# A change to a kernel

A Trainium2 kernel in raw Bass for eight cores. Each change is traced through the code before it is run; then its result is given, and at the end why.

## The inputs

From the reference program:

~~~python
kernel_name = 'mk_sandwich_d1_jaxref_1024_ee0b01'
def setup_inputs(seed: int = 0):
    np.random.seed(seed)
    _w = jnp.asarray
    def _L0_attn_setup():
        import jax, jax.numpy as jnp
        import numpy as np
        DIM = 1024
        def _circ_conv(x, key):
            D = x.shape[-1]
            return jnp.fft.irfft(jnp.fft.rfft(x, axis=-1) * jnp.fft.rfft(key), n=D, axis=-1)
        def _circ_corr(x, key):
            D = x.shape[-1]
            return jnp.fft.irfft(jnp.fft.rfft(x, axis=-1) * jnp.conj(jnp.fft.rfft(key)), n=D, axis=-1)
        key = jax.random.key(seed)
        k0, k1, k2 = jax.random.split(key, 3)
        B, T, D = (4, 2048, DIM)
        x = jax.random.normal(k0, (B, T, D), dtype=jnp.float32)
        bind_key = jax.random.normal(k1, (D,), dtype=jnp.float32) * 0.02
        unbind_key = jax.random.normal(k2, (D,), dtype=jnp.float32) * 0.02
        gate = jnp.ones((1,), dtype=jnp.float32)
        decay = jnp.asarray(0.9, dtype=jnp.float32)
        return {'x': x, 'bind_key': bind_key, 'unbind_key': unbind_key, 'gate': gate, 'decay': decay}
    _L0_attn_in = _L0_attn_setup()
    def _L0_ffn_setup():
        import jax, jax.numpy as jnp
        import numpy as np
        DIM = 1024
        HIDDEN = 3072
        SCALE = 1.0 / 127.0
        def _dequant(w_int, dtype):
            return w_int.astype(dtype) * jnp.asarray(SCALE, dtype)
        key = jax.random.key(seed)
        k_x, k_g, k_u, k_d = jax.random.split(key, 4)
        x = jax.random.normal(k_x, (4, 2048, DIM), dtype=jnp.float32)
        w_gate = jax.random.randint(k_g, (HIDDEN, DIM), -127, 128, dtype=jnp.int32)
        w_up = jax.random.randint(k_u, (HIDDEN, DIM), -127, 128, dtype=jnp.int32)
        w_down = jax.random.randint(k_d, (DIM, HIDDEN), -127, 128, dtype=jnp.int32)
        return {'x': x, 'w_gate': w_gate, 'w_up': w_up, 'w_down': w_down}
    _L0_ffn_in = _L0_ffn_setup()
    _d = {
        "L0_attn_x": _L0_attn_in["x"],
        "L0_attn_bind_key": _L0_attn_in["bind_key"],
        "L0_attn_unbind_key": _L0_attn_in["unbind_key"],
        "L0_attn_gate": _L0_attn_in["gate"],
        "L0_attn_decay": _L0_attn_in["decay"],
        "L0_ffn_w_gate": _L0_ffn_in["w_gate"],
        "L0_ffn_w_up": _L0_ffn_in["w_up"],
        "L0_ffn_w_down": _L0_ffn_in["w_down"],
    }
    _x0 = _d["L0_attn_x"]
    _d["L0_attn_x"] = jax.random.normal(jax.random.fold_in(jax.random.key(seed), 1), (8, 2048, 1024), dtype=_x0.dtype)
    del _x0
    return _d
~~~

## The kernel

This version passes the check below. Parts that the changes do not touch are left out, as marked.

~~~python
import itertools
import numpy as np
from contextlib import ExitStack
import concourse.bass as bass
import concourse.mybir as mybir
from concourse.bass_utils import run_bass_kernel_spmd
F32 = mybir.dt.float32
F16 = mybir.dt.float16
BF16 = mybir.dt.bfloat16
I32 = mybir.dt.int32
AF = mybir.ActivationFunctionType
ALU = mybir.AluOpType
TN = 16
ND = 8
NH = 24
NSLOT = 4
EPS = 1e-5
INV_D = 1.0 / 1024.0
INV127 = 1.0 / 127.0
UPS = INV127 * INV127
SLOTS = [(e, c) for c in range(2) for e in range(NSLOT)] + [(e, c) for e in range(NSLOT, 16) for c in range(2)]
UP_END = {e: max(n for n, (f, c) in enumerate(SLOTS) if f == e) for e in range(16)}
SCAN = {16 + 24 * (ch - 2) + d: (ch, d) for ch in (2, 3) for d in range(ND)}
RETR = {25 + 24 * (t // 4 - 2) + 4 * (t % 4) - (t == 15): t for t in range(8, 16)}
X1 = {s + 2: t for s, t in RETR.items()}
LN2 = {s + 3: t for s, t in RETR.items()}
STAT = {16 + 2 * i: 12 + i for i in range(4)}
# ... lines 28 to 36 stand in the diff
        self.sem, self.step, self.at, self.n, self.counting = sem, step, at, 0, counting
    def up(self, *item):
        self.n += self.step
        self.at[item] = self.n
        return self.sem, self.step
    def __getitem__(self, item):
        item = item if isinstance(item, tuple) else (item,)
        return self.sem, self.at.get(item, self.step) if self.counting else self.at[item]
def build_nc():
    at = {}
    program(at, True)
    return program(at, False)
def wslot(e):
    return e % 4 if e < 12 else e % 3
def wprev(e):
    return max((f for f in range(e) if wslot(f) == wslot(e)), default=None)
def program(at, counting):
    nc = bass.Bass("TRN2", target_bir_lowering=False)
    xin = nc.dram_tensor("xin", [TN, 128, 1024], F32, kind="ExternalInput")
    hki = nc.dram_tensor("hki", [128, 789], F32, kind="ExternalInput")
# ... lines 57 to 71 left out
    def sbuf(name, cols, dt, nbytes, off=None):
        if off is None:
            off = top[0]
            top[0] += (nbytes + 31) // 32 * 32
        return nc.alloc_sbuf_tensor_at(name, [128, cols], dt, offset=off), off
# ... lines 77 to 83 left out
    HOFF = [h0 + 2048 * e for e in range(NH)]
# ... lines 85 to 110 left out
    MA, TA, MB, TB, GF = col("ma"), col("ta"), col("mb"), col("tb"), col("gf")
    assert top[0] <= 229368, top[0]
    LF, _ = sbuf("lf", 512, F32, 2048, HOFF[0])
    CST, _ = sbuf("cst", 256, F16, 512, HOFF[1])
    CSE, _ = sbuf("cse", 384, F16, 768, HOFF[1] + 512)
    HKF, _ = sbuf("hkf", 789, F32, 3156, HOFF[2])
    WARM, _ = sbuf("warm", 512, BF16, 1024, HOFF[5])
    HK, _ = sbuf("hk", 789, BF16, 1578, HOFF[8])
    CSP, _ = sbuf("csp", 512, F16, 1024, HOFF[9])
    WGU.append(sbuf("wgu3", 2048, F16, 4096, HOFF[12])[0])
    XH = [[sbuf(f"xh{c}_{i}", 1024, F16, 2048, HOFF[b + i])[0] for i in range(4)] for c, b in enumerate((20, 12, 20, 20))]
    ZT = [sbuf(f"zt{c}", 4096, BF16, 8192, HOFF[b])[0] for c, b in enumerate((16, 8, 16, 16))]
    XT = [sbuf(f"xt{i}", 1024, F16, 2048, HOFF[14 + i])[0] for i in range(2)]
# ... lines 124 to 127 left out
    JNK = [sbuf(f"jnk{i}", 1024, BF16, 2048, HOFF[6 + i])[0] for i in range(2)]
    JNK.append(sbuf("jnk2", 1024, BF16, 2048, X2SOFF)[0])
    X2S1, _ = sbuf("x2s1", 1024, F16, 2048, HOFF[4])
    X2S2 = [sbuf(f"x2s2{i}", 1024, F16, 2048, WDOFF + 5 * 8192 + 2048 * i)[0] for i in range(2)]
    X2N, _ = sbuf("x2n", 8192, F16, 16384, XOFF[8])
    WP = [[sbuf(f"wp{i}{j}", 2048, F16, 4096, o)[0] for j, o in enumerate(oo)]
          for i, oo in enumerate(((XOFF[0], XOFF[1]), (XOFF[2], XOFF[3]), (XOFF[7], HOFF[22])))]
    WPH, _ = sbuf("wph", 8192, F16, 16384, HOFF[16])
    WS = [[sbuf(f"ws{i}{j}", 1536, F16, 3072, XOFF[4] + 6144 * i + 3072 * j)[0] for j in range(2)] for i in range(2)]
    HALL1, _ = sbuf("hall1", 22 * 1024, F16, 22 * 2048, HOFF[0])
    HTOP, _ = sbuf("htop", 2 * 1024, F16, 2 * 2048, XOFF[2])
    WA = [[sbuf(f"wa{k}{j}", 2048, F16, 4096, o)[0] for j, o in enumerate(oo)]
          for k, oo in ((8, (WDOFF + 4 * 8192, WDOFF + 4 * 8192 + 4096)), (9, (HOFF[20], WOFF[1])),
                        (10, (XOFF[7], HOFF[22])), (11, (WOFF[2], WOFF[0])))]
    TA_ = [sbuf(f"ta{i}", 2048, F16, 4096, XOFF[i])[0] for i in range(4)]
    TS = (dict(zip((5, 6, 7, 4), ((TA_[0], 512, 0), (TA_[1], 512, 0), (TA_[2], 512, 0), (TA_[3], 512, 0)))),
          dict(zip((5, 6, 7, 4), (None, (WGU[0], 512, 0), (WGU[1], 512, 0), (WGU[2], 512, 0)))))
    U2 = [sbuf(f"u2{j}", 512, F32, 2048, o)[0] for j, o in enumerate((GOFF, VOFF[0]))]
    U3 = [sbuf(f"u3{j}", 512, F32, 2048, o)[0] for j, o in enumerate((X2SOFF, VOFF[1]))]
    SILP = SIL + [sbuf(f"silp{i}", 512, F16, 1024, VOFF[1] + 2048 + 1024 * i)[0] for i in range(2)]
    TW1, _ = sbuf("tw1", 6144, F16, 12288, XOFF[12])
    X2TOFF = HOFF[0] - 16384
    TW2 = [sbuf(f"tw2{q}", 2048, F16, 4096, o)[0] for q, o in enumerate((XOFF[15], GOFF + 2048, X2TOFF))]
    TW4, _ = sbuf("tw4", 6144, F16, 12288, X2TOFF + 4096)
    SH = [[sbuf(f"sh{i}{j}", 1536, F16, 3072, o)[0] for j, o in enumerate(oo)]
          for i, oo in enumerate(((XOFF[7], XOFF[6] + 1024, WOFF[2]), (XOFF[0], XOFF[0] + 3072, XOFF[3]),
                                  (XOFF[4], XOFF[4] + 3072, XOFF[4] + 6144)))]
# ... lines 155 to 161 stand in the diff
    PT = ps("pt", 1024, F16)
    SR = [PA[:, 0:512], PA[:, 512:1024], PS[:], PC[:, 0:512], PC[:, 512:1024]]
    RP = [PB, PC]
    sca_in, cst_in, hk_in, cse_in, csp_in, idn_in = (dsig(n) for n in ("sca", "cst", "hk", "cse", "csp", "idn"))
    x_in = [dsig(f"xin{t}") for t in range(TN)]
    w_in = [dsig(f"wg{i}") for i in range(NSLOT)]
    wd_in = [dsig(f"wd{i}") for i in range(6)]
    wp_in = {(hf, s, j): dsig(f"wp{hf}{s}{j}") for hf in range(2) for s in range(3) for j in range(2)}
    spilled = [dsig(f"sp{t}") for t in range(TN)]
    x_back = [dsig(f"rl{t}") for t in range(TN)]
    stored = [dsig(f"st{t}") for t in range(TN)]
    stored_last = dsig("st11b")
    key_done, zf_done, scanned, retrieved, turned = (sig(n) for n in ("key", "zf", "scan", "retr", "turn"))
    gate_done, up_done, block_done, down_done, prod_done = (sig(n) for n in ("gate", "up", "block", "down", "prod"))
    v_const, bn_done, stat_done, zt_v, s8_done, v_half = (sig(n) for n in ("vconst", "bn", "stat", "ztv", "s8", "vhalf"))
    v_done, x1_done, x2t_v, folded, fold_strip = (sig(n) for n in ("v", "x1", "x2tv", "fold", "gfold"))
    h_done, token_sum, part_done, fin_done = (sig(n) for n in ("h", "tsum", "part", "fin"))
    down_sum, h_sum, c_done = (sig(n) for n in ("dsum", "hsum", "cdone"))
    a_const, xh_a, zt_a, sq_done, sqx_done, x2_done, x2t_a = (
# ... lines 181 to 190 left out
    PAIRS = ((8, 9, 10, 11), tuple(range(12)))
    PAIR_BANKS, pair_free, DB, db_free = [{}, {}], {}, [], {}
    ring = ["pc", "pc1", "ps", "pa0", "pa1", "pb0", "pb1"]
    last = {"pc": v_done[15, 1], "pc1": v_done[15, 1], "ps": zt_v[3, 5], "pa0": silu_done[30], "pa1": h_done[30],
            "pb0": silu_done[31], "pb1": h_done[31]}
    for hf in range(2):
        pair_free[hf, "start"] = dict(last)
        for k in PAIRS[hf]:
            a0, b0, c0, a1, c1, b1, spare = ring
            PAIR_BANKS[hf][k] = ((a0, b0, c0), (a1, b1, c1))
            pair_free[hf, k, b0], pair_free[hf, k, b1] = last[b0], last[b1]
            last.update({a0: silu_part[hf, k, 0], b0: silu_part[hf, k, 3], c0: part_done[hf, k, "c12", 0],
# ... lines 203 to 205 left out
        ring = [b1, a1, c1, spare, b0, c0, a0]
        DB.append([dict(a=spare, b=a1, c=b0), dict(a=a0, b=c0, c=b1), dict(a=c1, b=a1, c=spare), dict(a=b0, b=c0, c=a0, d=a1)])
        for j in range(4):
            for n in ("abc", "abcd")[j == 3]:
                db_free[hf, j, n] = last[DB[hf][j][n]]
            last.update({DB[hf][j]["a"]: y_done[8 * hf + j, 0], DB[hf][j]["b"]: y_done[8 * hf + 4 + j, 0],
                         DB[hf][j]["c"]: y_done[8 * hf + j, 1]})
    BK = {"pa0": PA[:, 0:512], "pa1": PA[:, 512:1024], "pb0": PB[:, 0:512], "pb1": PB[:, 512:1024],
          "pc": PC[:, 0:512], "pc1": PC[:, 512:1024], "ps": PS[:]}
    GU = ((PA, "pa0", "pa1"), (PB, "pb0", "pb1"))
    x2t3 = X2T[:].rearrange("p (d t) -> p d t", d=ND)
    pt3 = PT[:].rearrange("p (d t) -> p d t", d=ND)
    zt3 = ZT[0][:].rearrange("p (d t) -> p d t", d=ND)
    def x2_buf(t):
        return X2S2[t % 2] if t >= 8 else X2S1 if t % 2 else X2S
    def hcol(hf, f, col, n):
        ten, f = (HTOP, f - 22) if hf and f >= 22 else ((HALL, HALL1)[hf], f)
        return ten[:, 1024 * f + col:1024 * f + col + n]
    def x2n(c, d, i=None):
        if i is None:
            return X2N[:].rearrange("p (i c d t) -> p i c d t", c=2, d=ND, t=128)[:, :, c, d, :]
        o = 2048 * i + 1024 * c + 128 * d
        return X2N[:, o:o + 512].rearrange("p (d t) -> p d t", d=4)
    def tw(p, q):
        if p in (1, 2, 3, 7):
            row, c = {1: (0, 0), 2: (1, 0), 3: (1, 512), 7: (0, 512)}[p]
            return WD[:].rearrange("p (k r c) -> p k r c", r=2, c=1024)[:, 4 * q:4 * q + 4, row, c:c + 512]
# ... lines 233 to 244 stand in the diff
            if wait:
                e.wait_ge(*wait)
            for sg in range(4):
                i = e.matmul(bank[:, 128 * sg:512], XH[ch][sg][:, 128 * d:128 * d + 128], L[:, 0:512 - 128 * sg],
                             start=(sg == 0), stop=(sg == 3), skip_group_check=True)
            i.then_inc(*scanned.up(ch, d))
        def key_products(fc):
            if fc == 0:
                e.wait_ge(*v_const["hk"])
            for a in range(ND):
                i = e.matmul(PC[:, 512 * fc:512 * fc + 512], HK[:, 135 * fc + a:135 * fc + a + 128],
                             HK[:, 270 + a:270 + a + 512], start=(a == 0), stop=(a == ND - 1))
            i.then_inc(*key_done.up(fc))
        def scan_first():
            e.wait_ge(*v_const["l"])
            e.wait_ge(*xh_a[0])
            e.wait_ge(*xh_p[0])
            for d in range(ND):
                i = e.matmul(PA[:, 128 * d:128 * d + 128], XH[0][0][:, 128 * d:128 * d + 128], L[:, 0:128],
                             start=True, stop=True)
            i.then_inc(*zf_done.up())
        def scan_next(d, wait, first=False):
            if wait:
                e.wait_ge(*wait)
            if first:
                e.wait_ge(*a_const["l2"])
            for sg in range(4):
                if first and sg:
# ... lines 273 to 278 left out
        def retrieve(t, fc, wait=None):
# ... lines 280 to 283 left out
            for a in range(ND):
                if fc == 0 and t == 0 and a in (0, 4):
                    e.wait_ge(*(zt_v["first"] if a == 0 else zt_a["first"]))
# ... lines 287 to 305 left out
        def turn(t, *waits):
# ... lines 307 to 311 left out
            i.then_inc(*turned.up(t))
        def gate_up(n, half):
# ... lines 314 to 317 left out
            if n == 0 and half == 0:
                e.wait_ge(*x2t_a[0])
                e.wait_ge(*x2t_v[3])
            if n == 4 and half == 0:
                e.wait_ge(*x2t_v[6])
                e.wait_ge(*x2t_a[7])
# ... lines 324 to 341 left out
        scan_next(0, zt_v["first"], first=True)
        scan_next(2, None)
        scan_next(1, zt_a["first"])
# ... lines 345 to 368 left out
        turn(1, x2t_a[0])
# ... lines 370 to 389 left out
        for s in range(16, 64):
# ... lines 391 to 401 left out
            if s in RETR:
                retrieve_folded(RETR[s])
            if s in TURN:
                turn(TURN[s], x2t_a[TURN[s] - 1])
        def block(hf, k, m, p, key, first, last):
# ... lines 407 to 415 left out
            for d in range(4):
                w = S[:, col + 128 * d:col + 128 * d + 128] if raw is None else wcol(hf, k, raw[0], 1024 * m + raw[1] + 128 * d, 128)
                i = e.matmul(BK[key], w, moving(d), start=(first and d == 0), stop=(last and d == 3), skip_group_check=True)
# ... lines 419 to 459 left out
        def product(hf, j, p, key, first, last, lo=0, hi=512, ks=range(NH // 2)):
            for k in ks:
# ... lines 462 to 470 left out
                i = e.matmul(BK[key][:, 0:256] if lo else BK[key][:, 0:hi], w, tw(p, k // 4)[:, k % 4, lo:hi],
                             start=(first and k == 0), stop=(last and k == NH // 2 - 1), skip_group_check=True)
            if ks[-1] == NH // 2 - 1:
                i.then_inc(*prod_done.up(hf, j, p, lo))
        def p1(hf, j, ks=range(12)):
# ... lines 476 to 479 left out
        def p2(hf, j, ks=range(12)):
# ... lines 481 to 515 left out
        def down(hf):
            half = range(6), range(6, 12)
            p1(hf, 0); p1(hf, 1); p2(hf, 0); p5(hf, 0); p6(hf, 0); p2(hf, 1, half[0]); p7(hf, 0); p2(hf, 1, half[1]); p4(hf, 0); p3(hf, 0)
            p5(hf, 1); p6(hf, 1); p1(hf, 2); p7(hf, 1); p2(hf, 2); p4(hf, 1); p3(hf, 1)
            p5(hf, 2); p6(hf, 2); p1(hf, 3, half[0]); p7(hf, 2); p1(hf, 3, half[1]); p4(hf, 2); p3(hf, 2)
            p5(hf, 3); p6(hf, 3); p2(hf, 3, half[0]); p7(hf, 3); p2(hf, 3, half[1]); p4(hf, 3); p3(hf, 3)
        free.update(pc=v_done[15, 1], pc1=v_done[15, 1], ps=zt_v[3, 5],
                    pa0=silu_done[30], pa1=h_done[30], pb0=silu_done[31], pb1=h_done[31])
        for k in PAIRS[0]:
            pair(0, k)
            if k in (8, 9):
                turn(6 + k, x2t_a[5 + k])
        down(0)
# ... lines 529 to 531 left out
        down(1)
    def vector_program(e):
# ... lines 534 to 561 left out
        def x2t_out(t):
            e.wait_ge(*turned[t])
            e.tensor_copy(x2t3[:, :, 128 * t:128 * t + 128], pt3).then_inc(*x2t_v.up(t))
# ... lines 565 to 595 left out
        def token_sums(hf, i, last=False):
            def blk(r, c):
                return x2n(c, 4 * r, i) if hf else x2t3[:, 4 * r:4 * r + 4, 512 * c + 128 * i:512 * c + 128 * i + 128]
            def tv(p):
                if hf == 1 and p == 5:
                    return blk(0, 1)
                return TS[hf][p][0][:].rearrange("p (d t) -> p d t", d=4)[:, :, 128 * i:128 * i + 128]
            if last:
                e.tensor_tensor(tv(4), blk(1, 0), tv(6), ALU.subtract).then_inc(*token_sum.up(hf, i, 4))
                return
            e.tensor_tensor(tv(7), blk(1, 1), blk(0, 1), ALU.subtract).then_inc(*token_sum.up(hf, i, 1))
            e.wait_ge(*token_sum[hf, i, 1])
            e.tensor_tensor(tv(5), blk(0, 1), blk(0, 0), ALU.subtract).then_inc(*token_sum.up(hf, i, 2))
            e.wait_ge(*token_sum[hf, i, 2])
            e.tensor_tensor(tv(6), blk(1, 1), tv(5), ALU.subtract).then_inc(*token_sum.up(hf, i, 3))
            e.wait_ge(*token_sum[hf, i, 3])
            if hf == 0:
                e.tensor_tensor(tv(4), blk(1, 0), tv(6), ALU.subtract).then_inc(*token_sum.up(hf, i, 4))
# ... lines 614 to 622 left out
        e.tensor_copy(zt3[:, 0:4, 0:128], PA[:].rearrange("p (d t) -> p d t", d=ND)[:, 0:4, :]).then_inc(*zt_v.up("first"))
# ... lines 624 to 660 left out
        x2t_out(1)
# ... lines 662 to 665 left out
        x2t_out(2)
        x1_add(4)
        x2t_out(3)
# ... lines 669 to 674 left out
        x2t_out(4)
        h_out(0)
        x2t_out(5)
        x2t_out(6)
# ... lines 679 to 689 left out
        for s in range(16, 64):
# ... lines 691 to 702 left out
            if s in RETR:
                v_folded(RETR[s])
            if s in STAT:
                stats(STAT[s])
            if s in FOLD:
                fold(FOLD[s])
            if s in TSUM:
                if s == 41:
                    for t in range(4):
                        e.wait_ge(*spilled[t][0])
                token_sums(0, TSUM[s])
        def part(hf, k, name, m, dst, bank, src):
            e.tensor_tensor(dst, BK[bank], src[:], ALU.add).then_inc(*part_done.up(hf, k, name, m))
        def h_part(hf, k, i, r, c, src):
            e.wait_ge(*silu_part[hf, k, i])
            e.scalar_tensor_tensor(hcol(hf, 2 * k + r, 512 * c, 512), SILP[i][:], UPS, src,
                                   ALU.mult, ALU.mult).then_inc(*part_done.up(hf, k, "h", i))
        def pair(hf, k):
            (a0, b0, c0), (a1, b1, c1) = PAIR_BANKS[hf][k]
            e.wait_ge(*block_done[hf, k, 1, 2])
# ... lines 723 to 731 stand in the diff
            part(hf, k, "c22", 0, U3[0][:], c0, U3[0])
            e.wait_ge(*pair_copy[hf, k, "u3", 1])
            part(hf, k, "c22", 1, U3[1][:], c1, U3[1])
            e.wait_ge(*part_done[hf, k, "c22", 1])
            h_part(hf, k, 1, 1, 1, U3[1][:])
            e.wait_ge(*block_done[hf, k, 0, 3])
            part(hf, k, "c12", 0, U2[0][:], c0, U2[0])
            e.wait_ge(*block_done[hf, k, 1, 4])
            h_part(hf, k, 3, 1, 0, BK[b1])
            e.wait_ge(*block_done[hf, k, 1, 3])
            part(hf, k, "c12", 1, BK[c1], c1, U2[1])
            e.wait_ge(*part_done[hf, k, "c12", 1])
            h_part(hf, k, 2, 0, 1, BK[c1])
        def add_back(t, cols=((0, 1024),)):
            for i, (lo, hi) in enumerate(cols):
                e.wait_ge(*y_done[t, i if len(cols) > 1 else 1])
                if i == 0:
# ... lines 749 to 755 stand in the diff
        def down_weight_sums(p, q):
            if p == 5:
                for i in (2 * q, 2 * q + 1):
                    e.wait_ge(*wd_in[i][0])
                if q == 0:
                    for t in range(12, 16):
                        e.wait_ge(*x2_done[t])
                        e.wait_ge(*spilled[t][0])
                e.tensor_tensor(tw(5, q), tw(7, q), tw(1, q), ALU.subtract).then_inc(*down_sum.up(5, q))
            elif p == 6:
                e.wait_ge(*down_sum[5, q])
                if q == 1:
                    e.wait_ge(*turned[15])
                if q == 2:
                    e.wait_ge(*block_done[0, 11, 1, 3])
                e.tensor_tensor(tw(6, q), tw(3, q), tw(5, q), ALU.subtract).then_inc(*down_sum.up(6, q))
            elif p == 7:
                e.wait_ge(*down_sum[5, q])
                e.tensor_tensor(tw(7, q), tw(3, q), tw(7, q), ALU.subtract).then_inc(*down_sum.up(7, q))
# ... lines 775 to 778 left out
        def h_sums(hf, j, part, which):
            if part == 0:
                if hf:
                    src = HALL1[:].rearrange("p (k r c) -> p k r c", r=2, c=1024)
                else:
                    src = HALL[:].rearrange("p (k r c) -> p k r c", r=2, c=1024)[:, 0:11, :, :]
                a11, a12, a21, a22 = (src[:, :, r, c + 128 * j:c + 128 * j + 128] for c in (0, 512) for r in range(2))
                sums = [SH[hf * (1 + j % 2)][i][:, 0:1408].rearrange("p (k c) -> p k c", c=128) for i in range(3)]
                e.wait_ge(*part_done[hf, 10, "h", 2])
            else:
                a11, a12, a21, a22 = (hcol(hf, 22 + r, c + 128 * j, 128) for c in (0, 512) for r in range(2))
                sums = [SH[hf * (1 + j % 2)][i][:, 1408:1536] for i in range(3)]
                e.wait_ge(*part_done[hf, 11, "h", 2])
            for i in which:
                if i == 1:
                    if hf == 0:
                        e.wait_ge(*(prod_done[0, j - 1, 5, 0] if j else block_done[0, 10, 1, 3]))
                    else:
                        e.wait_ge(*(prod_done[1, j - 2, 3, 0] if j > 1 else block_done[1, 10 + j, 1, 3]))
                    e.tensor_tensor(sums[0], a21, a22, ALU.add).then_inc(*h_sum.up(hf, j, part, 1))
                elif i == 2:
                    e.wait_ge(*h_sum[hf, j, part, 1])
                    if hf == 0:
                        e.wait_ge(*(prod_done[0, j - 1, 6, 0] if j else block_done[0, 11, 1, 3]))
                    e.tensor_tensor(sums[1], sums[0], a11, ALU.subtract).then_inc(*h_sum.up(hf, j, part, 2))
                elif i == 3:
                    e.wait_ge(*h_sum[hf, j, part, 1])
                    e.tensor_tensor(a21, a11, a21, ALU.subtract).then_inc(*h_sum.up(hf, j, part, 3))
                else:
                    e.wait_ge(*h_sum[hf, j, part, 2])
                    if hf == 0:
                        e.wait_ge(*(prod_done[0, j - 1, 3, 0] if j else block_done[0, 11, 1, 3]))
                    e.tensor_tensor(sums[2], a12, sums[1], ALU.subtract).then_inc(*h_sum.up(hf, j, part, 4))
        def row_stats(hf, j, t, i, n, src):
            s = STA[:, 12 * j + (48 if t % 8 >= 4 else 0):][:, 0:6 * n]
            e.bn_stats(s[:, 6 * i:6 * i + 6], src).then_inc(*bn_done.up("y", t, i))
            if i == n - 1:
                e.wait_ge(*bn_done["y", t, i])
                e.bn_aggr(MV[:, 2 * t:2 * t + 2], s).then_inc(*stat_done.up("y", t))
        def tile_pair(hf, j):
# ... lines 819 to 827 stand in the diff
                row_stats(hf, 0, ta, 1, 4, a[:, 256:512])
            else:
                row_stats(hf, j, ta, 0, 2, a)
            e.wait_ge(*down_copy[hf, j, "u3"])
            e.tensor_tensor(U3[0][:], c, U3[0][:], ALU.add).then_inc(*c_done.up(hf, j, "c22"))
            e.wait_ge(*c_done[hf, j, "c22"])
            if last:
                d = BK[DB[hf][j]["d"]][:, 0:256]
                e.tensor_tensor(c[:, 0:256], c[:, 0:256], U2[0][:, 0:256], ALU.add).then_inc(*c_done.up(hf, j, "c", 0))
                e.wait_ge(*db_free[hf, j, "d"])
# ... lines 838 to 853 stand in the diff
                e.wait_ge(*prod_done[hf, j, 3, 256])
                row_stats(hf, 0, ta, 3, 4, d)
            else:
# ... lines 857 to 864 stand in the diff
            add_back(ta, ((0, 512), (512, 768), (768, 1024)) if last else ((0, 1024),))
        for k in PAIRS[0]:
            if k == 10:
                down_weight_sums(5, 0); down_weight_sums(6, 0)
            if k == 11:
                down_weight_sums(5, 1); down_weight_sums(6, 1)
                h_sums(0, 0, 0, (1, 3))
            pair(0, k)
        h_sums(0, 0, 1, (1,))
        h_sums(0, 0, 0, (2,))
        h_sums(0, 0, 1, (2, 3))
        down_weight_sums(5, 2); down_weight_sums(6, 2)
        for q in range(3):
            down_weight_sums(7, q)
        for q in range(3):
# ... lines 880 to 892 stand in the diff
            pair(1, k)
        h_sums(1, 0, 1, (1, 2, 3, 4))
        for j in range(4):
            tile_pair(1, j)
    def scalar_program(e):
        def xhat(t, lo=0, hi=1024):
            e.wait_ge(*rows["nb1", t])
            dst = XH[t // 4][t % 4] if t < 8 else XT[t % 2]
            e.activation(dst[:, lo:hi], X[t][:, lo:hi], AF.Identity, bias=NB1[:, t:t + 1],
                         scale=R1[:, t:t + 1]).then_inc(*xh_a.up(t))
        def gate_strip(fc):
            e.wait_ge(*key_done[fc])
            e.activation(G[:, 512 * fc:512 * fc + 512], PC[:, 512 * fc:512 * fc + 512], AF.Identity, bias=0.0,
                         scale=SCA[:, 1:2]).then_inc(*a_const.up("g", fc))
        def next_out(d):
            e.wait_ge(*scanned[0, d])
            e.activation(ZT[0][:, 512 * d + 128:512 * d + 512], SR[d % 5][:, 0:384], AF.Identity, bias=0.0,
                         scale=1.0).then_inc(*zt_a.up(0, d))
        def square(t):
# ... lines 912 to 918 left out
        def square_x(t):
            e.wait_ge(*x1_done[t])
            j = next(turns) if t < 8 else 2
            if junk_last[j]:
                e.wait_ge(*junk_last[j])
            e.activation(JNK[j][:], X[t][:], AF.Square, bias=MV[:, 2 * t:2 * t + 1], scale=-1.0,
                         accum_out=SQX[:, t:t + 1]).then_inc(*sqx_done.up(t))
            junk_last[j] = sqx_done[t]
        turns = itertools.cycle((0, 1))
        junk_last = [None, None, None]
        def x2_scale(t, *waits):
            e.wait_ge(*rows["nb3", t])
            for w in waits:
                e.wait_ge(*w)
            e.activation(x2_buf(t)[:], X[t][:], AF.Identity, bias=NB3[:, t:t + 1],
                         scale=R3[:, t:t + 1]).then_inc(*x2_done.up(t))
        def x2t_out(t):
            e.wait_ge(*turned[t])
            if t < 8:
                dst = x2t3[:, :, 128 * t:128 * t + 128]
            else:
                o = 2048 * (t % 4) + 1024 * (t // 4 - 2)
                dst = X2N[:, o:o + 1024].rearrange("p (d t) -> p d t", d=ND)
                e.wait_ge(*spilled[8 + t % 4][0])
            e.activation(dst, pt3, AF.Identity, bias=0.0, scale=1.0).then_inc(*x2t_a.up(t))
# ... lines 944 to 963 left out
        e.activation(zt3[:, 4:8, 0:128], PA[:].rearrange("p (d t) -> p d t", d=ND)[:, 4:8, :], AF.Identity, bias=0.0,
                     scale=1.0).then_inc(*zt_a.up("first"))
# ... lines 966 to 982 left out
        square_x(0)
        square(2)
        x2_scale(0)
        square_x(1)
        x2t_out(0)
        square(3)
        x2_scale(1)
        square_x(2)
        square_x(3)
        x2_scale(2, turned[0])
        square(5)
        x2_scale(3, turned[1])
        square(4)
        square_x(5)
        e.wait_ge(*v_const["z"])
        e.activation(ONCE[:], NHF[:], AF.Silu, bias=Z[:], scale=1.0)
        square_x(4)
        x2_scale(5, turned[3])
        square(6)
        x2_scale(4, turned[2])
        square(7)
        silu(0)
        square_x(6)
        square_x(7)
        x2_scale(6, turned[4])
        silu(1)
        x2_scale(7, turned[5])
        silu(2)
        x2t_out(7)
# ... lines 1012 to 1023 left out
        for s in range(16, 64):
            if s % 2 == 0:
                silu(s // 2)
            if s in LN2 and s < 63:
                square_x(LN2[s])
            if s in X2:
                if X2[s] == 8:
                    e.wait_ge(*fold_strip["diff"])
                x2_scale(X2[s], *([turned[X2[s] - 2]] if X2[s] >= 10 else []))
            if s in X2T2:
                x2t_out(X2T2[s])
            if s in RETR:
                if s == 25:
                    e.wait_ge(*turned[6])
                square(RETR[s])
        def pair(hf, k):
            (a0, b0, c0), (a1, b1, c1) = PAIR_BANKS[hf][k]
            first = k == PAIRS[hf][0]
            def copy(name, m, dst, bank):
                e.activation(dst, BK[bank], AF.Identity, bias=0.0, scale=1.0).then_inc(*pair_copy.up(hf, k, name, m))
            def seed(m, a, b):
                e.wait_ge(*block_done[hf, k, m, 1])
                e.wait_ge(*pair_free[hf, k, b])
                copy("p1", m, BK[b], a)
            def silu_of(i, src):
                if not first:
                    e.wait_ge(*part_done[hf, k - 1, "h", i])
                elif hf == 0 and i < 2:
                    e.wait_ge(*h_done[30 + i])
                elif hf == 1:
# ... lines 1054 to 1065 stand in the diff
                    e.wait_ge(*(part_done[hf, k - 1, "c12", 1] if m else silu_part[hf, k - 1, 2]))
                elif m == 1:
                    e.wait_ge(*(fin_done[7, 0] if hf else x1_done[14]))
                else:
                    e.wait_ge(*(c_done[0, 3, "c", 0] if hf else zt_v[3, 5]))
                copy("u2", m, U2[m][:], b)
            e.wait_ge(*block_done[hf, k, 0, 2])
            silu_of(0, BK[a0])
            for m, b in ((0, b0), (1, b1)):
                e.wait_ge(*block_done[hf, k, m, 7])
                if not first:
                    e.wait_ge(*(part_done[hf, k - 1, "h", 1] if m else silu_part[hf, k - 1, 1]))
                elif m == 1:
                    e.wait_ge(*(fin_done[3, 0] if hf else x1_done[15]))
# ... lines 1080 to 1089 stand in the diff
            e.activation(dst, src, AF.Identity, bias=0.0, scale=1.0).then_inc(*down_copy.up(hf, j, name))
        def seed_down(hf, j):
            e.wait_ge(*prod_done[hf, j, 1, 0])
            e.wait_ge(*db_free[hf, j, "b"])
            copy("p1", hf, j, BK[DB[hf][j]["b"]], BK[DB[hf][j]["a"]])
        def keep_u2(hf, j):
            e.wait_ge(*prod_done[hf, j, 6, 0])
            e.wait_ge(*(c_done[hf, j - 1, "c", 0] if j else silu_part[hf, 11, 2]))
            copy("u2", hf, j, U2[0][:], BK[DB[hf][j]["b"]])
        def keep_u3(hf, j):
            e.wait_ge(*prod_done[hf, j, 7, 0])
            e.wait_ge(*(y_done[8 * hf + 3 + j, 1] if j else silu_part[hf, 11, 1]))
            copy("u3", hf, j, U3[0][:], BK[DB[hf][j]["b"]])
        def scale_row(hf, j, t):
            a, b, c = (BK[DB[hf][j][n]] for n in "abc")
            e.wait_ge(*rows["r1y", t])
            e.wait_ge(*(fin_done[t - 1, 0] if j else part_done[hf, 11, "h", 2]))
            pieces = [(0, 512, b), (512, 1024, U3[0][:])] if t % 8 >= 4 else [(0, 512, a), (512, 1024, c)]
            if t == 11:
                pieces[1:] = [(512, 768, c[:, 0:256]), (768, 1024, BK[DB[hf][j]["d"]][:, 0:256])]
            for i, (lo, hi, src) in enumerate(pieces):
                e.activation(V[t % 8 < 4][:, lo:hi], src, AF.Identity, bias=0.0, scale=R1[:, t:t + 1]).then_inc(*y_done.up(t, i))
        def down(hf):
            ta, tb = 8 * hf, 8 * hf + 4
            seed_down(hf, 0); seed_down(hf, 1)
# ... lines 1115 to 1130 stand in the diff
        down(1)
        e.wait_ge(*fin_done[11, 2])
        e.dma_start(out=out[11, :, 768:1024], in_=xr(11, 768, 1024)).then_inc(*stored_last.up(0))
    def gpsimd_program(e):
        def row(name, t, dst, src, s1, s2, op0, op1):
            e.tensor_scalar(dst[:, t:t + 1], src, s1, s2, op0, op1).then_inc(*rows.up(name, t))
        def power(name, t, dst):
            e.wait_ge(*rows[name + "a", t])
            e.tensor_tensor(dst[:, t:t + 1], dst[:, t:t + 1], NHF[:], ALU.pow).then_inc(*rows.up(name, t))
        def ln1_rows(t):
            e.wait_ge(*stat_done[t])
            row("r1a", t, R1, MV[:, 2 * t + 1:2 * t + 2], EPS, 1.0, ALU.add, ALU.mult)
            power("r1", t, R1)
            e.wait_ge(*rows["r1", t])
            row("nb1", t, NB1, MV[:, 2 * t:2 * t + 1], R1[:, t:t + 1], -1.0, ALU.mult, ALU.mult)
        def xhat(t, lo=0, hi=1024):
            e.wait_ge(*rows["nb1", t])
            dst = XH[t // 4][t % 4] if t < 8 else XT[t % 2]
            e.tensor_scalar(dst[:, lo:hi], X[t][:, lo:hi], R1[:, t:t + 1], NB1[:, t:t + 1], ALU.mult,
# ... lines 1150 to 1154 left out
        def lna_first(t):
# ... lines 1156 to 1159 left out
            row("ta", t, TA, MA[:, t:t + 1], MA[:, t:t + 1], EPS, ALU.mult, ALU.subtract)
        def lna_last(t):
            e.wait_ge(*sq_done[t])
            e.wait_ge(*rows["ta", t])
            row("r2a", t, R2, SQV[:, t:t + 1], INV_D, TA[:, t:t + 1], ALU.mult, ALU.subtract)
            power("r2", t, R2)
        def ln2_first(t):
# ... lines 1167 to 1169 left out
            row("tb", t, TB, MB[:, t:t + 1], MB[:, t:t + 1], EPS, ALU.mult, ALU.subtract)
        def ln2_last(t):
            e.wait_ge(*sqx_done[t])
            e.wait_ge(*rows["tb", t])
# ... lines 1174 to 1187 left out
        def load_pair(hf, k, j, *waits):
            for w in waits:
                e.wait_ge(*w)
            if hf and k >= 3 and j == 0:
                e.wait_ge(*block_done[1, k - 3, 1, 3])
            if (hf, k) == (1, 2):
                dst = WPH[:].rearrange("p (b c) -> p b c", c=1024)[:, 4 * j:4 * j + 4, 0:512]
                src = wgu[2 * k + j, :, :].rearrange("p (b c) -> p b c", c=512)
            else:
                dst, src = (WP[k % 3] if hf else WA[k - 8])[j][:], wgu[2 * k + j, :, :]
            e.dma_start(out=dst, in_=src).then_inc(*wp_in[hf, k % 3, j].up(hf, k))
# ... lines 1199 to 1269 left out
        for s in range(16, 64):
# ... lines 1271 to 1281 left out
            if s in RETR:
                t = RETR[s]
# ... lines 1284 to 1290 left out
            if s == 29:
                load_pair(0, 8, 0, fold_strip["gm"])
                load_pair(0, 8, 1)
# ... lines 1294 to 1297 left out
            if s == 53:
                load_pair(0, 9, 0, scanned[3, 7])
            if s == 55:
                load_pair(0, 9, 1, up_done[UP_END[13]])
            if s == 61:
                load_pair(0, 10, 0, spilled[7][0])
                load_pair(0, 10, 1)
            if s == 63:
                load_pair(0, 11, 0, up_done[UP_END[14]])
                load_pair(0, 11, 1, up_done[UP_END[15]])
# ... lines 1308 to 1310 left out
        weight_sums(0, 10, 1)
        load_wd(4)
        weight_sums(0, 11, 0)
        weight_sums(0, 11, 1)
        e.wait_ge(*turned[15])
        load_wd(5)
        def down(t):
            e.wait_ge(*stat_done["y", t])
            row("r1ya", t, R1, MV[:, 2 * t + 1:2 * t + 2], EPS, 1.0, ALU.add, ALU.mult)
            power("r1y", t, R1)
            e.wait_ge(*rows["r1y", t])
            row("gf", t, GF, MV[:, 2 * t:2 * t + 1], R1[:, t:t + 1], NC2[:, t:t + 1], ALU.mult, ALU.add)
        down(4); down(0); down(5)
        load_pair(1, 0, 0, stored[4][0], stored[0][0])
        load_pair(1, 0, 1)
        down(1); down(6)
        load_pair(1, 1, 0, stored[5][0], stored[1][0])
        load_pair(1, 1, 1)
        down(2)
# ... lines 1330 to 1343 stand in the diff
                weight_sums(1, k + 2, 1)
        for t in ORD_OUT[1]:
            down(t)
    def sync_program(e):
        for t in range(TN):
            if t >= 5:
                e.wait_ge(*x_in[t - 5][0])
            elif t == 2:
                e.wait_ge(*x_in[0][0])
            e.dma_start(out=X[t][:], in_=xin[t, :, :]).then_inc(*x_in[t].up(0))
            if t == 0:
                e.dma_start(out=HKF[:], in_=hki[:, :]).then_inc(*hk_in.up(0))
            if t == 1:
                e.dma_start(out=CSE[:], in_=csei[:, :]).then_inc(*cse_in.up(0))
            if t == 3:
                e.dma_start(out=CSP[:], in_=cspi[:, :]).then_inc(*csp_in.up(0))
                e.dma_start(out=IDN[:], in_=idni[:, :]).then_inc(*idn_in.up(0))
        for t in range(TN):
            e.wait_ge(*x1_done[t])
# ... lines 1363 to 1366 left out
        def store(t):
            for j, (lo, hi) in enumerate(((0, 512), (512, 768)) if t == 11 else ((0, 1024),)):
                e.wait_ge(*fin_done[t, j])
                dst = out[t, :, lo:hi] if t == 11 else dram3(t, out)
                e.dma_start(out=dst, in_=xr(t, lo, hi)).then_inc(*stored[t].up(j))
# ... lines 1372 to 1376 left out
        e.wait_ge(*prod_done[0, 1, 4, 0])
# ... lines 1378 to 1386 left out
        for t in range(TN):
            e.wait_ge(*stored[t][1 if t == 11 else 0])
# ... lines 1389 to 1442 left out
~~~

## The check

Each version is built for the chip and then run in the instruction-level simulator with its race detector on. The run must end, and the outputs must be finite and agree with the reference within bounds. A version can fail by a data race, a semaphore race, a deadlock, NaN or inf, wrong values, a read of memory that it has not written, or a refusal by the build. The simulator fills memory that was never written with NaN and refuses most reads of bytes that still belong to an earlier tile. The race detector takes semaphore waits and drains, with what follows from them, as order. Queue order serves between TensorE's matmuls and transposes, except in the row-tile case below; on another engine it does not order a compute instruction's write after an earlier compute instruction's read, whatever the distance. It also counts as data races, when nothing orders them, two engines on one PSUM bank and 32-partition quadrant, reads included; two matmuls from different row tiles of one tiling mode into one bank and quadrant; and two Pool instructions in which different Q7 cores both read or both write the same 16 partitions, the cores being counted from each operand's start partition. A wait on an engine's compute instruction covers its earlier compute instructions. Most reads of SBUF or PSUM bytes last written under another tensor's name are refused, padding included.

## Change 1, to the kernel above

~~~diff
--- before.py
+++ after.py
@@ -28,9 +28,9 @@
 XHAT = {24 + 4 * i: 12 + i for i in range(4)}
 FOLD = {26 + 4 * i: 12 + i for i in range(4)}
 TSUM = {41 + 2 * i: i for i in range(4)}
-X2 = {s + 4: t for s, t in RETR.items() if s + 4 < 64}
-TURN = {s + 7: t for s, t in RETR.items() if s + 7 < 64}
-X2T2 = {s + 8: t for s, t in RETR.items() if s + 8 < 64}
+X2 = {s + 4: t for s, t in RETR.items() if t < 14}
+TURN = {s + 7: t for s, t in RETR.items() if t < 14}
+X2T2 = {s + 8: t for s, t in RETR.items() if t < 13}
 ORD_OUT = [tuple(t for j in range(4) for t in (8 * hf + 4 + j, 8 * hf + j)) for hf in range(2)]
 class Sig:
     def __init__(self, sem, step, at, counting):
@@ -155,7 +155,8 @@
     XR = [None] * TN
     for t, o in zip(ORD_OUT[0][0:4] + ORD_OUT[1], XOFF[0:4] + XOFF[8:12] + WOFF + [XOFF[7]]):
         XR[t] = sbuf(f"xr{t}", 1024, F32, 4096, o)[0]
-    HR = [sbuf(f"hr{i}", 4096, F32, 16384, HOFF[8 * i])[0] for i in range(2)]
+    HR = [sbuf(f"hr{i}", 4096, F32, 16384, HOFF[8 * i])[0] for i in range(3)]
+    HRP = {6: (0, 0), 2: (1, 256), 7: (1, 0), 3: (2, 256)}
     ps = lambda n, cols, dt: es.enter_context(nc.psum_tensor(n, [128, cols], dt))
     PA, PB, PC = ps("pa", 1024, F32), ps("pb", 1024, F32), ps("pc", 1024, F32)
     PS = ps("psc", 512, F32)
@@ -233,12 +234,12 @@
         ten, o = (TW1, 2048 * q) if p == 5 else (TW2[q], 0) if p == 6 else (TW4, 2048 * q)
         return ten[:, o:o + 2048].rearrange("p (k c) -> p k c", c=512)
     def xr(t, lo=0, hi=1024):
-        if t in (6, 2, 7, 3):
-            o = 256 * (t in (6, 2))
-            return HR[t < 4][:].rearrange("p (b c) -> p b c", c=512)[:, :, o:o + 128]
+        if t in HRP:
+            i, o = HRP[t]
+            return HR[i][:].rearrange("p (b c) -> p b c", c=512)[:, :, o:o + 128]
         return XR[t][:, lo:hi]
     def dram3(t, ap):
-        return ap[t, :, :].rearrange("p (b c) -> p b c", c=128) if t in (6, 2, 7, 3) else ap[t, :, :]
+        return ap[t, :, :].rearrange("p (b c) -> p b c", c=128) if t in HRP else ap[t, :, :]
     def tensor_program(e):
         free = {}
         def scan_group(ch, d, bank, wait):
@@ -723,9 +724,10 @@
             if hf == 1 and k == 0:
                 e.wait_ge(*prod_done[0, 3, 4, 0])
                 e.wait_ge(*stored[6][0])
-                e.wait_ge(*stored[7][0])
             if hf == 1 and k == 4:
                 e.wait_ge(*stored[2][0])
+                e.wait_ge(*stored[7][0])
+            if hf == 1 and k == 8:
                 e.wait_ge(*stored[3][0])
             h_part(hf, k, 0, 0, 0, BK[a1])
             e.wait_ge(*pair_copy[hf, k, "u3", 0])
@@ -749,7 +751,7 @@
                     e.wait_ge(*rows["gf", t])
                     e.wait_ge(*x_back[t][0])
                 v = V[t % 8 < 4][:, lo:hi]
-                if t in (6, 2, 7, 3):
+                if t in HRP:
                     v = v.rearrange("p (b c) -> p b c", c=128)
                 e.scalar_tensor_tensor(xr(t, lo, hi), v, GF[:, t:t + 1], xr(t, lo, hi),
                                        ALU.subtract, ALU.add).then_inc(*fin_done.up(t, i))
@@ -819,9 +821,6 @@
             a, b, c = (BK[DB[hf][j][n]] for n in "abc")
             ta, tb = 8 * hf + j, 8 * hf + 4 + j
             last = (hf, j) == (1, 3)
-            if hf and not last and j < 3:
-                h_sums(1, j + 1, 0, (1, 2, 3, 4))
-                h_sums(1, j + 1, 1, (1, 2, 3, 4))
             e.wait_ge(*prod_done[hf, j, 2, 0])
             if last:
                 row_stats(hf, 0, ta, 0, 4, a[:, 0:256])
@@ -838,16 +837,16 @@
                 e.tensor_tensor(d, c[:, 256:512], U2[0][:, 256:512], ALU.add).then_inc(*c_done.up(hf, j, "c", 1))
             else:
                 e.tensor_tensor(c, c, U2[0][:], ALU.add).then_inc(*c_done.up(hf, j, "c", 0))
-            more = hf == 0 and j < 3
+            more = j < 3
             if more:
-                h_sums(0, j + 1, 0, (1,))
-                h_sums(0, j + 1, 1, (1,))
+                h_sums(hf, j + 1, 0, (1,))
+                h_sums(hf, j + 1, 1, (1,))
             row_stats(hf, j, tb, 0, 2, U3[0][:])
             e.wait_ge(*prod_done[hf, j, 4, 0])
             row_stats(hf, j, tb, 1, 2, b)
             if more:
-                h_sums(0, j + 1, 0, (2, 3))
-                h_sums(0, j + 1, 1, (2, 3))
+                h_sums(hf, j + 1, 0, (2, 3))
+                h_sums(hf, j + 1, 1, (2, 3))
             e.wait_ge(*prod_done[hf, j, 3, 0])
             if last:
                 row_stats(hf, 0, ta, 2, 4, c[:, 0:256])
@@ -857,8 +856,11 @@
                 row_stats(hf, j, ta, 1, 2, c)
             add_back(tb)
             if more:
-                h_sums(0, j + 1, 0, (4,))
-                h_sums(0, j + 1, 1, (4,))
+                h_sums(hf, j + 1, 0, (4,))
+                h_sums(hf, j + 1, 1, (4,))
+            if hf == 0 and j < 2:
+                for i in (2 * j, 2 * j + 1):
+                    token_sums(1, i)
             if (hf, j) == (0, 3):
                 for i in range(4):
                     token_sums(1, i, last=True)
@@ -880,13 +882,9 @@
             down_weight_sums(4, q)
         h_sums(0, 0, 0, (4,))
         h_sums(0, 0, 1, (4,))
+        e.wait_ge(*x2t_a[15])
         for j in range(4):
             tile_pair(0, j)
-            if j in (0, 1):
-                for i in (2 * j, 2 * j + 1):
-                    if i == 0:
-                        e.wait_ge(*x2t_a[15])
-                    token_sums(1, i)
         for k in PAIRS[1]:
             if k == 11:
                 h_sums(1, 0, 0, (1, 2, 3, 4))
@@ -1054,12 +1052,13 @@
                     e.wait_ge(*(part_done[0, 11, "h", i] if i < 2 else fin_done[3, 0]))
                 e.activation(SILP[i][:], src, AF.Silu, bias=Z[:], scale=INV127).then_inc(*silu_part.up(hf, k, i))
             seed(0, a0, b0)
-            if first:
-                if hf:
-                    scale_row(0, 3, 3)
-                else:
-                    square_x(15)
+            if first and hf:
+                scale_row(0, 3, 7)
+            elif first:
+                square_x(15)
             seed(1, a1, b1)
+            if first and hf:
+                scale_row(0, 3, 3)
             for m, b in ((0, b0), (1, b1)):
                 e.wait_ge(*block_done[hf, k, m, 6])
                 if not first:
@@ -1080,10 +1079,14 @@
                 else:
                     e.wait_ge(*(y_done[7, 1] if hf else sqx_done[15]))
                 copy("u3", m, U3[m][:], b)
+            if hf == 0 and k < 11:
+                x2t_out(5 + k)
             e.wait_ge(*part_done[hf, k, "c22", 0])
             silu_of(1, U3[0][:])
             e.wait_ge(*block_done[hf, k, 0, 4])
             silu_of(3, BK[b0])
+            if hf == 0 and k < 10:
+                x2_scale(6 + k, turned[4 + k])
             e.wait_ge(*part_done[hf, k, "c12", 0])
             silu_of(2, U2[0][:])
         def copy(name, hf, j, dst, src):
@@ -1115,16 +1118,11 @@
             keep_u2(hf, 0); keep_u3(hf, 0); scale_row(hf, 0, tb)
             keep_u2(hf, 1); scale_row(hf, 0, ta); seed_down(hf, 2); keep_u3(hf, 1); scale_row(hf, 1, tb + 1)
             keep_u2(hf, 2); scale_row(hf, 1, ta + 1); keep_u3(hf, 2); seed_down(hf, 3); scale_row(hf, 2, tb + 2)
-            keep_u2(hf, 3); scale_row(hf, 2, ta + 2); keep_u3(hf, 3); scale_row(hf, 3, tb + 3)
+            keep_u2(hf, 3); scale_row(hf, 2, ta + 2); keep_u3(hf, 3)
             if hf:
-                scale_row(hf, 3, ta + 3)
+                scale_row(hf, 3, tb + 3); scale_row(hf, 3, ta + 3)
         for k in PAIRS[0]:
             pair(0, k)
-            if k == 8:
-                x2t_out(14)
-                x2_scale(15, turned[13])
-            if k == 9:
-                x2t_out(15)
         down(0)
         for k in PAIRS[1]:
             pair(1, k)
@@ -1330,14 +1328,14 @@
         weight_sums(1, 0, 0)
         weight_sums(1, 0, 1)
         down(7)
+        down(3)
         load_pair(1, 2, 0, prod_done[0, 3, 4, 0])
         load_pair(1, 2, 1)
-        down(3)
         weight_sums(1, 1, 0, prod_done[0, 3, 6, 0], h_sum[0, 3, 1, 4])
         weight_sums(1, 1, 1)
         for k in range(NH // 2):
             if k + 3 < NH // 2:
-                load_pair(1, k + 3, 0, *([prod_done[0, 3, 4, 0]] if k == 2 else []))
+                load_pair(1, k + 3, 0, *([prod_done[0, 3, 4, 0], stored[3][0]] if k == 2 else []))
                 load_pair(1, k + 3, 1)
             if k + 2 < NH // 2:
                 weight_sums(1, k + 2, 0)
~~~

### Trace

1. Hunks in order.
- Slot maps: `X2`, `TURN` and `X2T2` are bounded by t instead of by slot.
- `HR` grows to three tensors at HOFF[0], [8], [16]; `HRP` maps tiles 6, 2, 7, 3.
- `xr` and `dram3` use `HRP`.
- Vector `pair`: `stored[7]` moves to k = 4 and `stored[3]` to k = 8.
- `add_back` uses `HRP`.
- `tile_pair`: the half-1 `h_sums` are split up as in half 0; `token_sums(1, i)` moves inside it.
- The wait on `x2t_a[15]` moves ahead of the `tile_pair(0, j)` loop.
- Scalar `pair`: `scale_row(0,3,7)` and `(0,3,3)` are placed around `seed(1)`; `x2t_out(5+k)` and `x2_scale(6+k)` are added.
- Scalar `down(0)` loses tile 7's scaling, and the calls after pairs 8 and 9 go.
- Pool: `down(3)` precedes `load_pair(1,2)`; `load_pair(1,5)` also waits on `stored[3]`.

2. Slot maps. `RETR` has slots 25, 29, 33, 37, 49, 53, 57, 60 for t = 8..15. Old `X2` ended with t = 14 at 61; the new one ends with t = 13. `TURN` is unchanged, since 57+7 = 64 was already excluded. Old `X2T2` had t = 13 at 61; the new one stops at t = 12 (57). The scalar engine therefore owes x2_scale(14), x2_scale(15) and x2t_out(13..15). Pair 8 supplies x2t_out(13) and x2_scale(14), pair 9 supplies x2t_out(14) and x2_scale(15), and pair 10 supplies x2t_out(15). Each occurs once and each kind in its old order, so the counters stay consistent. Whether another program reads these maps is in left-out lines.

3. Can these moves deadlock? TensorE runs `pair(0, 8)`, `turn(14, x2t_a[13])`, `pair(0, 9)`, `turn(15, x2t_a[14])`. In scalar pair 8, x2t_out(13) waits for turned[13], issued at slot 60. x2_scale(14) waits for turned[12] and the row nb3[14], whose square is at slot 60. turn(14) then has both inputs. Scalar pair 9 waits for turned[14], which TensorE issues before its own pair 9. x2_scale(15) needs sqx_done[15] from the `square_x(15)` at the start of pair 8. x2t_out(15) in pair 10 needs turned[15], issued before TensorE's pair 10. No cycle.

4. Memory of the delayed accesses. x2_scale(14) writes X2S2[0], last read by turn(12); the argument `turned[4 + k]` is turned[12]. x2_scale(15) uses turned[13]. X[14] and X[15] are read later than before; TW1 covers XOFF[12..14] and TW2[0] XOFF[15]. The vector engine's `down_weight_sums(5, 0)` waits `x2_done[t]` for 12..15 at k = 10; x2_done[15] comes in scalar pair 9, so this is ordered and reachable. `load_wd(5)`, over X2S2, waits for turned[15]. PT is read by x2t_out(13) before turn(14) through x2t_a[13]. Closed.

5. HR geometry. Each tensor is 16384 bytes, eight H rows of 2048. Tile 6 takes bytes 0..511 of rows 0..7, tile 7 bytes 0..511 of rows 8..15, tile 2 bytes 1024..1535 of rows 8..15, and tile 3 bytes 1024..1535 of rows 16..23. In H columns these are 0..255 or 512..767, the columns of half 0's j = 0 and 1. Tiles 2 and 7 are disjoint. WPH shares rows 16..23 but `[:, 4*j:4*j+4, 0:512]` stops at byte 1023, below tile 3. Slot WP[2][1] at HOFF[22] covers rows 22 and 23 whole; its first user, k = 5, now waits `stored[3][0]` on j = 0, and j = 1 follows that wait. That question closes.

6. Half-1 H writes over HR. `h_part(1, k, ...)` writes rows 2k and 2k+1. Rows 0..7 (k = 0..3) hold tile 6: waited at k = 0. Rows 8..15 (k = 4..7) hold 2 and 7: both waited at k = 4. Rows 16..21 (k = 8..10) hold 3: waited at k = 8. Rows 22 and 23 go to HTOP.

7. Could the reload come before the last reader of those columns? Raw readers on TensorE for j = 0 and 1 end with p4(1), and sync has `e.wait_ge(*prod_done[0, 1, 4, 0])`. The `h_sums(0, 1, *, (4,))` read of a12 touches columns 640..767, which are in the 256 offset regions. That region formerly held tiles 6 and 2, and now holds 2 and 3, with rows 22..23 added through part 1. The remaining sync waits are left out, so this cannot be decided from the printed lines. For offset 0 the readers are p1, p2 and sums 1..3, all before p4(1).

8. Tile 7's scaling after `seed(0)`. With half 0's final ring, pair (1,0) has a0 = old b1 (free at y_done[1,1]), b0 = old a1 (y_done[6,0]), a1 = old spare (y_done[2,1]), c1 = old b0 (y_done[3,0]), b1 = old c0 (y_done[7,0]). seed(0) needs y_done[6,0], which `down(0)` already produced. seed(1) needs y_done[7,0], produced by `scale_row(0, 3, 7)` just before it. scale_row(3) then releases c1. Its wait for p1 of m = 1 through seed(1) is a cycle only if TensorE used c1 before that p1; the block order is left out, but c1 belongs to m = 1, whose p1 likely comes first.

9. Does vector work stall in a circle? add_back(7) needs y_done[7,1], hence TensorE's first p1 of pair (1,0). That needs raw X2N and WP[0]. The final token sums (p = 4), which follow add_back(7), feed p4. p3(0,3) needs h_sums emitted in tile_pair(0,2). rows r1y[7] comes from `down(7)`, placed before anything that waits on pair (1,0). TensorE's opening waits are left out; the printed lines show no cycle.

10. Buffers of this step. U3[0], read by scale_row(7), is overwritten by the u3 copy only after y_done[7,1]. U2[1] at VOFF[0] waits fin_done[7,0]. U3[1] at VOFF[1] waits fin_done[3,0], and so do SILP 2 and 3. V[0] for tile 7 waits fin_done[6,0]. Closed.

11. Half-1 `h_sums`. In tile_pair(1,0), sum 1 for j = 1 waits `block_done[1,11,1,3]`. For j = 2 it waits prod_done[1,0,3,0], for j = 3 prod_done[1,1,3,0], so reuse of SH[1] and SH[2] stays guarded. TensorE's p5(1) follows p3(0) and needs sum 1, emitted after the "c" add and before the wait for p4(0). Sum 4 comes after add_back(tb), which needs y_done[tb,1], issued by the scalar engine before that. Read-after-write between sums keeps its h_sum waits, which the Trainium skill demands even on one VectorE queue. No cycle appears.

12. token_sums(1, i) for j = 0 and 1 now precede add_back(ta). They write WGU[0] and WGU[1] and X2N in place. The wait for prod_done[0,0,3,0] shows pairs 9 and 11 finished with their `WA` buffers, and x2t_a[15] is waited earlier. Safe.

13. Pool order. down(3) needs stat_done["y",3], taken before add_back(7), so it does not depend on the scalar tail. `stored[3]` at loop k = 2 needs scale_row(3), add_back(3) and its store, and the gf row comes from the now earlier down(3). No circle.

14. The riskiest access is tile 3 in HR[2], over rows shared with WPH, WP[2] and half-1 H; it closes by the 0:512 slice, the added `stored[3][0]` wait at k + 3 = 5 and the wait at k = 8. Residual risk is the unprinted sync reload waits and the block order in TensorE's pair. No printed line gives a fault, so a pass is forecast.

Verdict before the run: it passes the check (chance of passing: 78 in 100).

### Result

The version passed the check. It also gave the right result on a Trainium2 chip.

## Why change 1 passed

A near version failed with a data race:

~~~text
RaceCondition: Single-core race (core 0)
WRITE(wp21_147) without proper synchronization with prior op READ(hr2_201) that updates s_st3 to 16, but this WRITE only waited on s_st3 >= 0. Both are SDMA packets (numbered per (queue, engine) ring, over the whole run, in the order their producers registered them): prior is packets on HWDGE queue of SP (qSPDynamicHW) engines 0,1,2,3,4,5,6,7,8,9,10,11,12,13,14,15 (#51 on engine 0); current is packets on SWDGE queue 0 (qPoolDynamic) engines 0,1,2,3,4,5,6,7,8,9,10,11,12,13,14,15 (#41 on engine 0): different DMA queues, and nothing but a waited semaphore orders packets across queues. Remedy: wai [cut]
[cut]
~~~

From that version to this one:

~~~diff
--- before.py
+++ after.py
@@ -1336,5 +1336,5 @@
         for k in range(NH // 2):
             if k + 3 < NH // 2:
-                load_pair(1, k + 3, 0, *([prod_done[0, 3, 4, 0]] if k == 2 else []))
+                load_pair(1, k + 3, 0, *([prod_done[0, 3, 4, 0], stored[3][0]] if k == 2 else []))
                 load_pair(1, k + 3, 1)
             if k + 2 < NH // 2:
~~~

The weakest place is the third `HR` tensor. `HR[2]` lies at HOFF[16], sixteen kilobytes long, so it spans H rows 16 to 23, and `HRP` puts output tile 3 there at offset 256. `WP[2][1]` sits at HOFF[22], inside that span. Half 1's pair 5 is the first of its pairs to load into slot `WP[k % 3]` with k % 3 = 2, because pair 2 goes to `WPH` instead. `WPH` also covers those rows but its write is sliced `0:512`, short of tile 3's bytes 1024 to 1535.

The line that keeps pair 5 right is `load_pair(1, k + 3, 0, *([prod_done[0, 3, 4, 0], stored[3][0]] if k == 2 else []))`. The j = 1 load, the one into `WP[2][1]`, follows it on the Pool queue, after that wait.

The near version's call lacks only `stored[3][0]`. Its message names the write to `wp21` and the prior read of `hr2` that raises `s_st3`: the store of tile 3 on the SP queue, unordered with the Pool load. The rule, in the message and in the Trainium skill's DMA page, is that only a waited semaphore orders DMAs on different queues. Half 1's H writes into rows 16 to 21 are held by the `stored[3][0]` wait at k == 8; its rows 22 and 23 go to `HTOP`.

The trace in hindsight. The forecast was right. Step 5 decided it: it found that `HOFF[22]` covers rows 22 and 23 and that `stored[3][0]` guards them; the near run confirms it. Step 7 is false where it puts the `(4,)` read of a12 at columns 640..767: the tuple in `h_sums` gives a12 c = 0 and r = 1, so for j = 1 it reads columns 128..255, which lie in the offset 0 regions. Its list of offset 0 readers is wrong too: it names sum 1, which reads only a21 and a22 from column 512 on, and omits sum 4. Step 7's reload order and step 9's opening TensorE waits rested on left-out lines, and step 8 inferred the block order; the pass settles these for the simulator's check, and the chip run gave the right result.

To carry over. When a DMA-stored tile moves to a new buffer, list every later load whose slot overlaps its bytes and check that the loading queue waits, directly or through a chain of waits, on that tile's store semaphore.
